# A change to a kernel

A Trainium2 kernel in Tile. Each change is traced through the code before it is run; then its result is given, and at the end why.

## The inputs

From the reference program:

~~~python
kernel_name = 'mk_recurrent_d1_jaxref_r4_78e0d2'
~~~

The reference program's inputs, by name, type and shape:

~~~text
L0_attn_x: float32 [8, 512, 512]
L0_attn_Wq: float32 [512, 512]
L0_attn_Wk: float32 [512, 512]
L0_attn_Wv: float32 [512, 512]
L0_attn_Wo: float32 [512, 512]
L0_attn_Wg1: float32 [512, 32]
L0_attn_Wg2: float32 [32, 512]
L0_attn_norm_weight: float32 [512]
L0_ffn_gate_w: float32 [16, 512]
L0_ffn_Wg: float32 [16, 512, 128]
L0_ffn_Wu: float32 [16, 512, 128]
L0_ffn_Wd: float32 [16, 128, 512]
L0_ffn_sWg: float32 [512, 128]
L0_ffn_sWu: float32 [512, 128]
L0_ffn_sWd: float32 [128, 512]
L0_ffn_shared_gate_w: float32 [512, 1]
~~~

## The kernel

This version passes the check below. Parts that the changes do not touch are left out, as marked.

~~~python
from contextlib import ExitStack, contextmanager, nullcontext
import numpy as np
import concourse.bass as bass
import concourse.tile as tile
from concourse import mybir
from concourse._compat import with_exitstack
from concourse.ap import dram_disjoint_views
F32 = mybir.dt.float32
F16 = mybir.dt.float16
I32 = mybir.dt.int32
U32 = mybir.dt.uint32
AF = mybir.ActivationFunctionType
ALU = mybir.AluOpType
AX = mybir.AxisListType
P = 128
B, N, D = 8, 512, 512
H, HD = 16, 32
G, HG = 4, 4
C = 128
NC = N // C
NT = B * NC
KC = D // P
E, F, TOPK = 16, 128, 4
EA = E + 1
RK = HD
Q = 32
LN_EPS, RMS_EPS = 1e-5, 1e-6
BASE = 10000.0
NB = (B * N * TOPK + E * (P - 1)) // P
WE = KC * 2 * F + D
TMP = 4
FIRST = 2
NBQ = -(-NB // 4)
QUAD = 4
GROUP = 16
SWAP = [(i + HD // 2) % HD for i in range(HD)]
def shape_constants():
# ... lines 38 to 44 left out
    dq = np.exp(lam[:, None] * (i[None, :] + f(1.0)))
    c["dq"] = np.repeat(dq.reshape(G, HG, 1, C), HD, axis=2).reshape(G, P, C).transpose(1, 0, 2)
    c["dk"] = np.exp(lam[None, :] * (f(C) - f(1.0) - i[:, None]))
    lc = np.exp(lam * f(C))
    c["lamc"] = np.repeat(lc.reshape(G, HG, 1), HD, axis=2).reshape(G, P).T
    half = HD // 2
    theta = (f(BASE) ** (f(-2.0) * np.arange(half, dtype=f) / f(HD))).astype(f)
    ang = (np.arange(N, dtype=f)[None, :] * theta[:, None]).astype(f)
    c["cos"] = np.tile(np.cos(ang), (2 * HG, 1))
    c["sin"] = np.tile(np.concatenate([-np.sin(ang), np.sin(ang)], axis=0), (HG, 1))
    c["ident"] = np.eye(P)
    sel = np.zeros((P, H - HG + Q))
    exp = np.zeros((H, G, P))
# ... lines 58 to 62 left out
    c["four"] = np.tile(np.eye(Q), (P // Q, P // Q))
    c["fold"] = np.tile(np.eye(Q)[:, :EA], (P // Q, 1))
    c["tri"] = np.triu(np.ones((P, P)), 1)
    c["iota_e"] = np.tile(np.arange(E), (P, 1))
    c["reset"] = np.tile((np.arange(NT) > 0)[None], (P, E)).reshape(P, E * NT)
    out = {k: np.ascontiguousarray(v.reshape(P, -1), dtype=f) for k, v in c.items()}
    out["exp"] = exp.reshape(H, D).astype(f)
    out["iota_b"] = (np.arange(P, dtype=f)[:, None] // Q * NBQ + np.arange(NBQ, dtype=f)).astype(f)
    out["whole"] = np.tile(np.arange(NB), (P, 1)).astype(np.float16)
    out["token"] = (
        np.arange(NT)[None, :] * P + np.arange(P)[:, None] - B * N // 2).astype(np.float16)
    return out
@with_exitstack
def tile_block(ctx: ExitStack, tc: tile.TileContext, a: dict, out: bass.AP):
    nc = tc.nc
    PSUM = bass.MemoryType.PSUM
    x = a["x"]
    dram = ctx.enter_context(tc.tile_pool(name="dram", bufs=1, space=bass.MemoryType.DRAM))
    const = ctx.enter_context(tc.tile_pool(name="const", bufs=1))
    pp = ctx.enter_context(tc.tile_pool(name="pp", bufs=1, space=PSUM))
    def bank(tag, name):
        return pp.tile([P, 512], F32, tag=tag, name=name, bufs={"a": 4, "k": 1, "m": 1, "d": 2}[tag])
    xn_d = dram.tile([B * N, D + E], F32, name="xn_d", tag="xn_d")
    xT_d = [dram.tile([P, KC * N], F32, name=f"xT_d{b}", tag=f"xT_d{b}") for b in range(B)]
    sh_d = [dram.tile([N, D], F32, name=f"sh_d{b}", tag=f"sh_d{b}") for b in range(B)]
    s_d = [dram.tile([N, D], F32, name=f"s_d{b}", tag=f"s_d{b}") for b in range(FIRST)]
    y_d = dram.tile([NB * P, D], F32, name="y_d", tag="y_d")
    def load(pool, name, shape, dt=F32):
        t = pool.tile(shape, dt, tag=name, name=name, bufs=1)
        flat = t if len(shape) == 2 else t.rearrange(
            "p a b -> p (a b)" if len(shape) == 3 else "p a b c -> p (a b c)")
        nc.sync.dma_start(flat, a[name])
        return t
    def load_w(pool, name):
        t = pool.tile([P, KC, D], F32, tag=name, name=name, bufs=1)
        nc.sync.dma_start(t, a[name].rearrange("(k p) n -> p k n", p=P))
        return t
    root = const.tile([P, 1], F32, tag="root", name="root")
    nc.vector.memset(root, -0.5)
    eps_rms = const.tile([P, 1], F32, tag="eps_rms", name="eps_rms")
    nc.vector.memset(eps_rms, RMS_EPS)
# ... lines 104 to 107 left out
    att = ctx.enter_context(tc.tile_pool(name="att", bufs=1, side="left"))
    scr1 = left.enter_context(tc.tile_pool(name="scr1", bufs=1, side="left"))
    p1 = right.enter_context(tc.tile_pool(name="p1", bufs=1, side="right"))
    xs_of = {}
    def load_x(b):
        t = p1.tile([P, NC, D], F32, tag="x", name=f"x_{b}", bufs=3)
        rows = x[b].rearrange("(t p) d -> p t d", p=P)
        for ts in [slice(i, i + 1) for i in range(NC)] if b == 0 else [slice(0, NC)]:
            nc.sync.dma_start(t[:, ts, :], rows[:, ts, :])
        xs_of[b] = t
    load_x(0)
    ident = load(const, "ident", [P, P])
    rt_w = load(p1, "rt_w", [P, KC, Q])
    fold = load(p1, "fold", [P, EA])
    load_x(1)
    sw = p1.tile([P, WE], F32, tag="sw", name="sw", bufs=1)
    nc.sync.dma_start(sw, a["experts"][:, E, :])
    iota_e = load(p1, "iota_e", [P, E])
    tri = load(p1, "tri", [P, P])
    reset = load(p1, "reset", [P, E * NT])
    token = load(const, "token", [P, NT], F16)
    whole = load(const, "whole", [P, NB], F16)
    iota_b = load(p1, "iota_b", [P, NBQ])
    ones = p1.tile([P, P], F32, tag="ones", name="ones")
    nc.vector.memset(ones, 1.0)
    load_x(2)
    wv = load_w(const, "wv")
    wg1 = load(const, "wg1", [P, KC, Q])
    wg2 = load(const, "wg2", [P, P])
    four = load(const, "four", [P, P])
# ... lines 138 to 149 left out
    w4 = p1.tile([P, NT, TOPK], F32, tag="w4", name="w4")
    posi = const.tile([P, TOPK, NT], I32, tag="posi", name="posi")
    sp = const.tile([P, 2, TOPK * NT], F16, tag="slot", name="sp")
    eoff = const.tile([P, 2, NBQ], I32, tag="eoff", name="eoff")
    def of_block(what, i):
        return eoff[i // NBQ * Q : i // NBQ * Q + 1, what, i % NBQ : i % NBQ + 1]
    idx = p1.tile([P, TOPK, NT], F32, tag="idx", name="idx")
    last_pe = []
    @contextmanager
    def on_pe():
        with tc.issue_after(last_pe[-1]) if last_pe else nullcontext():
            yield
        traced = nc.cur_bb.bb.instructions
        last_pe.append(next(
            i for i in reversed(traced) if i.engine == mybir.EngineType.PE))
    def behind(engine):
        last = next(
            (i for i in reversed(nc.cur_bb.bb.instructions) if i.engine == engine), None)
        return tc.issue_after(last) if last else nullcontext()
    POOL, DVE, ACT = (
        mybir.EngineType.Pool, mybir.EngineType.DVE, mybir.EngineType.Activation)
    xT_of, xT1_of, plT_of, lg_of, h1_of, sg_of = ({} for _ in range(6))
    oh = p1.tile([P, TOPK, E, NT], F32, tag="oh", name="oh")
    mask = p1.tile([P, E, NT], F32, tag="mask", name="mask")
    def norm(b):
        xs = xs_of[b]
        mv = p1.tile([P, NC, 2], F32, tag="mv", name=f"mv_{b}", bufs=2)
        rstd = p1.tile([P, NC], F32, tag="rstd", name=f"rstd_{b}", bufs=2)
        tiles = [slice(t, t + 1) for t in range(NC)] if b == 0 else [slice(0, NC)]
        def stand(engine):
            return behind(engine) if b < 2 else nullcontext()
        def center(ts):
            for t in range(ts.start, ts.stop):
                with stand(DVE):
                    nc.vector.tensor_scalar(
                        xs[:, t, :], xs[:, t, :], mv[:, t, 0:1], rstd[:, t : t + 1],
                        ALU.subtract, ALU.mult)
        for i, ts in enumerate(tiles):
            for t in range(ts.start, ts.stop):
                st = p1.tile([P, 6], F32, tag="st", name=f"st_{b}_{t}", bufs=4)
                with stand(DVE):
                    nc.vector.bn_stats(st, xs[:, t, :])
                with stand(DVE):
                    nc.vector.bn_aggr(mv[:, t, :], st)
            with stand(POOL):
                nc.gpsimd.tensor_scalar(rstd[:, ts], mv[:, ts, 1], LN_EPS, None, ALU.add)
            with stand(POOL):
                nc.gpsimd.tensor_tensor(
                    rstd[:, ts], rstd[:, ts],
                    root.to_broadcast([P, ts.stop - ts.start]), ALU.pow)
            if i:
                center(tiles[i - 1])
        center(tiles[-1])
        nc.sync.dma_start(
            xn_d[b * N : (b + 1) * N, :D].rearrange("(t p) d -> p t d", p=P), xs)
    def turn(b):
        xs = xs_of.pop(b)
        if b:
            xT = p1.tile([P, KC, N], F32, tag="xT1", name=f"xT1_{b}", bufs=2)
        else:
            xT = xT_of[b] = att.tile([P, KC, N], F32, tag="xT", name=f"xT_{b}", bufs=1)
        xT1_of[b] = xT
        for t in range(NC):
            ps = bank("a", f"psT_{b}_{t}")
            with on_pe():
                for k in range(KC):
                    nc.tensor.transpose(
                        ps[:, k * P : (k + 1) * P], xs[:, t, k * P : (k + 1) * P], ident)
            nc.scalar.copy(
                xT[:, :, t * P : (t + 1) * P], ps.rearrange("p (k n) -> p k n", n=P))
        if b:
            nc.sync.dma_start(xT_d[b], xT.rearrange("p k n -> p (k n)"))
    def route_1(b):
        plT = bank("a", f"plT_{b}")
        with on_pe():
            for k in range(KC):
                nc.tensor.matmul(
                    plT[k * Q : (k + 1) * Q, :], lhsT=rt_w[:, k, :], rhs=xT1_of[b][:, k, :],
                    start=True, stop=True)
        lT = p1.tile([P, N], F32, tag="lT", name=f"lT_{b}", bufs=1)
        nc.vector.tensor_copy(lT, plT)
        plT_of[b] = lT
    def route_2(b):
        lT = plT_of.pop(b)
        pl = bank("a", f"pl_{b}")
        with on_pe():
            for t in range(NC):
                nc.tensor.matmul(
                    pl[:, t * EA : (t + 1) * EA], lhsT=lT[:, t * P : (t + 1) * P], rhs=fold,
                    start=True, stop=True)
        lg = p1.tile([P, NC, EA], F32, tag="lg", name=f"lg_{b}", bufs=2)
        nc.vector.tensor_copy(lg.rearrange("p t e -> p (t e)"), pl[:, : NC * EA])
        sg = p1.tile([P, NC], F32, tag="sg", name=f"sg_{b}", bufs=2)
        nc.scalar.activation(sg, lg[:, :, E], AF.Sigmoid)
        sg_of[b] = sg
        mx = p1.tile([P, NC, 8], F32, tag="mx", name=f"mx_{b}", bufs=2)
        ix = p1.tile([P, NC, 8], U32, tag="ix", name=f"ix_{b}", bufs=2)
# ... lines 247 to 252 left out
        e4 = p1.tile([P, NC, TOPK], F32, tag="e4", name=f"e4_{b}", bufs=2)
# ... lines 254 to 256 left out
        den = p1.tile([P, NC], F32, tag="den", name=f"den_{b}", bufs=2)
        nc.vector.tensor_reduce(den, e4, axis=AX.X, op=ALU.add)
        nc.vector.reciprocal(den, den)
        nc.vector.tensor_tensor(
            w4[:, bt, :], e4, den.unsqueeze(2).to_broadcast([P, NC, TOPK]), ALU.mult)
        for q in range(TOPK):
            nc.vector.tensor_tensor(
                oh[:, q, :, bt], idx[:, q, bt].unsqueeze(1).to_broadcast([P, E, NC]),
                iota_e.unsqueeze(2).to_broadcast([P, E, NC]), ALU.is_equal)
        for q in range(1, TOPK):
            nc.vector.tensor_tensor(
                mask[:, :, bt], mask[:, :, bt] if q > 1 else oh[:, 0, :, bt], oh[:, q, :, bt],
                ALU.add)
    def share_1(b):
        pg = bank("m", f"pg_{b}")
        pu = bank("d", f"pu_{b}")
        for ps, o in ((pg, 0), (pu, F)):
            with on_pe():
                for k in range(KC):
                    nc.tensor.matmul(
                        ps, lhsT=sw[:, k * 2 * F + o : k * 2 * F + o + F],
                        rhs=xT1_of[b][:, k, :], start=(k == 0), stop=(k == KC - 1))
        sl = p1.tile([P, N], F32, tag="sl", name=f"sl_{b}", bufs=2)
        nc.scalar.activation(sl, pg, AF.Silu)
        h = p1.tile([P, N], F32, tag="h1", name=f"h1_{b}", bufs=2)
        nc.vector.tensor_tensor(h, sl, pu, ALU.mult)
        h1_of[b] = h
    def share_2(b):
        h, sg = h1_of.pop(b), sg_of.pop(b)
        xT1_of.pop(b)
        sh = p1.tile([P, NC, D], F32, tag="sh1", name=f"sh1_{b}", bufs=2)
        for t in range(NC):
            py = bank("dmaa"[t], f"pys_{b}_{t}")
            with on_pe():
                nc.tensor.matmul(
                    py, lhsT=h[:, t * P : (t + 1) * P], rhs=sw[:, KC * 2 * F :],
                    start=True, stop=True)
            if t % 2:
                nc.vector.tensor_scalar(sh[:, t, :], py, sg[:, t : t + 1], None, ALU.mult)
            else:
                nc.scalar.activation(sh[:, t, :], py, AF.Copy, scale=sg[:, t : t + 1])
        nc.sync.dma_start(sh_d[b].rearrange("(t p) d -> p t d", p=P), sh)
    def sort():
        wt = p1.tile([P, NT, E], F32, tag="h1", name="wt", bufs=2)
        wr = p1.tile([P, NT, E], F32, tag="sl", name="wr", bufs=2)
        for r in range(TOPK):
            nc.gpsimd.tensor_tensor(
                wr if r else wt, oh[:, r].rearrange("p e t -> p t e"),
                w4[:, :, r : r + 1].to_broadcast([P, NT, E]), ALU.mult)
            if r:
                nc.gpsimd.tensor_tensor(wt, wt, wr, ALU.add)
        nc.sync.dma_start(xn_d[:, D:].rearrange("(t p) e -> p t e", p=P), wt)
        mf = mask.rearrange("p e t -> p (e t)")
        total = p1.tile([P, E * NT], F32, tag="lT", name="total", bufs=1)
        at = p1.tile([P, E, NT], F32, tag="at", name="at")
        af = at.rearrange("p e t -> p (e t)")
        for to, by, name in ((total, ones, "total"), (af, tri, "before")):
            ps = bank("a", f"p{name}")
            with on_pe():
                nc.tensor.matmul(ps, lhsT=by, rhs=mf, start=True, stop=True)
            nc.scalar.copy(to, ps)
        yield
        incl = p1.tile([P, E, NT], F32, tag="incl", name="incl")
        fl = incl.rearrange("p e t -> p (e t)")
        with behind(DVE):
            nc.vector.tensor_tensor_scan(fl, reset, total, 0.0, ALU.mult, ALU.add)
        ci = p1.tile([P, E], I32, tag="ci", name="ci")
        with behind(DVE):
            nc.vector.tensor_scalar(ci, incl[:, :, NT - 1], float(P - 1), None, ALU.add)
        with behind(DVE):
            nc.vector.tensor_scalar(ci, ci, 7, None, ALU.logical_shift_right)
        nb = p1.tile([P, E], F32, tag="nb", name="nb")
        with behind(DVE):
            nc.vector.tensor_copy(nb, ci)
        end = p1.tile([P, E], F32, tag="end", name="end")
        with behind(DVE):
            nc.vector.tensor_tensor_scan(end, ones[:, :E], nb, 0.0, ALU.mult, ALU.add)
        with behind(DVE):
            nc.vector.tensor_tensor(nb, end, nb, ALU.subtract)
        with behind(DVE):
            nc.vector.tensor_scalar(nb, nb, float(P), None, ALU.mult)
        yield
        with behind(DVE):
# ... lines 340 to 342 left out
        with behind(DVE):
            nc.vector.tensor_tensor(at, at, nb.unsqueeze(2).to_broadcast([P, E, NT]), ALU.add)
        yield
        oa = p1.tile([P, TOPK, E, NT], F32, tag="x", name="oa", bufs=3)
        pos = p1.tile([P, TOPK, NT], F32, tag="pos", name="pos")
        bl = p1.tile([P, 2, TOPK, NT], I32, tag="bl", name="bl")
        for r in range(TOPK):
            with behind(DVE):
                nc.vector.tensor_tensor(oa[:, r], oh[:, r], at, ALU.mult)
            with behind(DVE):
                nc.vector.tensor_reduce(
                    pos[:, r], oa[:, r].rearrange("p e t -> p t e"), axis=AX.X, op=ALU.add)
            with behind(DVE):
                nc.vector.tensor_copy(posi[:, r], pos[:, r])
# ... lines 357 to 364 left out
        cm = p1.tile([P, NBQ, E], F32, tag="xT1", name="cm", bufs=2)
# ... lines 366 to 369 left out
        ef = p1.tile([P, NBQ], F32, tag="ef", name="ef")
        with behind(DVE):
            nc.vector.tensor_reduce(ef, cm, axis=AX.X, op=ALU.add)
        with behind(DVE):
            nc.vector.tensor_scalar(eoff[:, 0], ef, float(E - 1), float(WE), ALU.min, ALU.mult)
        with behind(DVE):
            nc.vector.tensor_scalar(eoff[:, 1], ef, float(E - 1), float(D), ALU.min, ALU.add)
        yield
    def table(room):
        acc = room[:, :NB]
        free = [2 * NB + 2]
        half = room.bitcast(F16)
        quads = GROUP // QUAD
        def part(*shape):
            n = int(np.prod(shape))
            free[0] += n
            flat = half[:, free[0] - n : free[0]]
            return flat.rearrange("p (q j) -> p q j", j=QUAD) if len(shape) == 2 else (
                flat.rearrange("p (u q j) -> p u q j", u=quads, j=QUAD))
        count = part(NB, QUAD)
        nc.scalar.copy(count, whole.unsqueeze(2).to_broadcast([P, NB, QUAD]))
        homes = [(part(quads, P, QUAD), part(quads, NB, QUAD)) for _ in range(2)]
        def rows(of, n):
            return of.rearrange("p (u j) -> p u j", j=QUAD).unsqueeze(2).to_broadcast(
                [P, of.shape[-1] // QUAD, n, QUAD])
        def make(i):
            place, block = homes[i // GROUP % 2]
            for u in range(0, quads, 2):
                us = slice(u, u + 2)
                lists = slice(i + u * QUAD, i + (u + 2) * QUAD)
                first = lists.start % NT
                def counts(n):
                    return count[:, :n].unsqueeze(1).to_broadcast([P, 2, n, QUAD])
                nc.vector.tensor_tensor(
                    place[:, us], counts(P), rows(sp[:, 0, lists], P), ALU.is_equal)
                nc.vector.tensor_tensor(
                    place[:, us], place[:, us], rows(token[:, first : first + 2 * QUAD], P),
                    ALU.mult)
                nc.vector.tensor_tensor(
                    block[:, us], counts(NB), rows(sp[:, 1, lists], NB), ALU.is_equal)
        make(0)
        yield
        for i in range(0, TOPK * NT, GROUP):
            if i + GROUP < TOPK * NT:
                make(i + GROUP)
            yield
            place, block = homes[i // GROUP % 2]
            pn = bank("a", f"pn_{i}")
            for some in ((0, 5), (5, 10), (10, GROUP)):
                with on_pe():
                    for j in range(*some):
                        nc.tensor.matmul(
                            pn[:, :NB], lhsT=place[:, j // QUAD, :, j % QUAD],
                            rhs=block[:, j // QUAD, :, j % QUAD], start=(j == 0),
                            stop=(j == GROUP - 1))
                if some[1] == GROUP:
                    if i:
                        nc.vector.tensor_tensor(acc, acc, pn[:, :NB], ALU.add)
                    else:
                        nc.vector.tensor_copy(acc, pn[:, :NB])
                yield
        t = const.tile([P, NB], I32, tag="slot", name="slot")
# ... lines 432 to 434 left out
    def home(b):
        return other[0] if other and (b - FIRST) % 2 else att
    def load_xT(b):
        xT = home(b).tile([P, KC, N], F32, tag="xT", name=f"xT_{b}", bufs=1)
        nc.sync.dma_start(xT.rearrange("p k n -> p (k n)"), xT_d[b])
        xT_of[b] = xT
    slots = []
# ... lines 442 to 444 left out
    def value(b, t):
        if t == 0:
            v_of[b] = att.tile([P, NC, D], F32, tag="v", name=f"v_{b}", bufs=2)
        pv = bank("d" if t % 2 else "m", f"pv_{b}_{t}")
        for k in range(KC):
            with on_pe():
                nc.tensor.matmul(
                    pv, lhsT=xT_of[b][:, k, t * P : (t + 1) * P], rhs=wv[:, k, :],
                    start=(k == 0), stop=(k == KC - 1))
            between[0]()
        nc.scalar.copy(v_of[b][:, t, :], pv)
    def gate_1(b):
        pg1 = bank("a", f"pg1_{b}")
        with on_pe():
            for k in range(KC):
                nc.tensor.matmul(
                    pg1[k * Q : (k + 1) * Q, :], lhsT=wg1[:, k, :], rhs=xT_of[b][:, k, :],
                    start=True, stop=True)
        g1_of[b] = att.tile([P, N], F32, tag="tmp", name=f"g1_{b}", bufs=TMP)
        nc.vector.tensor_copy(g1_of[b], pg1)
    def gate_2(b):
        pf = bank("a", f"pf_{b}")
        with on_pe():
            nc.tensor.matmul(pf, lhsT=four, rhs=g1_of[b], start=True, stop=True)
        g1_of[b] = att.tile([P, N], F32, tag="tmp", name=f"g2_{b}", bufs=TMP)
        nc.vector.tensor_copy(g1_of[b], pf)
    def gate_3(b):
        on_of[b] = home(b).tile([P, G, N], F32, tag="on", name=f"on_{b}", bufs=1)
        g1 = g1_of.pop(b)
        p2s = [bank("a", f"p2_{b}_{g}") for g in range(G)]
        with on_pe():
            for g in range(G):
                gq = slice(g * Q, (g + 1) * Q)
                nc.tensor.matmul(
                    p2s[g], lhsT=wg2[gq, :], rhs=g1[gq, :], start=True, stop=True)
        for g in range(G):
            nc.scalar.activation(on_of[b][:, g, :], p2s[g], AF.Sigmoid)
    def rotated(b, g, n, w):
# ... lines 483 to 489 left out
        s = att.tile([P, N], F32, tag="tmp", name=f"s{n}_{b}_{g}", bufs=TMP)
        nc.scalar.activation(s, ps, AF.Silu)
        w_ = att.tile([P, N], F32, tag="tmp", name=f"sw{n}_{b}_{g}", bufs=TMP)
        nc.vector.stream_shuffle(w_, s, SWAP)
        r = att.tile([P, N], F32, tag=f"{n}T", name=f"{n}T_{b}_{g}", bufs=2)
# ... lines 495 to 498 left out
    def key(b, g):
        kT_of[g] = rotated(b, g, "k", wk)
    def query(b, g):
        qT_of[g] = rotated(b, g, "q", wq)
    def by_token(b, g):
        pk = bank("k", f"pk_{b}_{g}")
        with on_pe():
            for c in range(NC - 1):
                nc.tensor.transpose(
                    pk[:, c * P : (c + 1) * P], kT_of[g][:, c * C : (c + 1) * C], ident)
        kd = scr[0].tile([P, NC - 1, HG, HD], F32, tag="kd", name=f"kd_{b}_{g}")
        nc.vector.tensor_tensor(
            kd, pk[:, : (NC - 1) * P].rearrange("p (c h d) -> p c h d", c=NC - 1, d=HD),
            dk[:, g * HG : (g + 1) * HG].unsqueeze(1).unsqueeze(3).to_broadcast(
                [P, NC - 1, HG, HD]), ALU.mult)
        kd_of[g] = pk[:, (NC - 1) * P :], kd
    def scores(b, g):
# ... lines 516 to 523 left out
        kT, qT = kT_of.pop(g), qT_of.pop(g)
# ... lines 525 to 533 left out
        st = scr[0].tile([P, NC - 1, HD], F32, tag="state", name=f"state_{b}_{g}")
# ... lines 535 to 540 left out
        qd = scr[0].tile([P, NC - 1, C], F32, tag="qd", name=f"qd_{b}_{g}")
# ... lines 542 to 545 left out
        for j in range(HG):
            s = scr[0].tile([P, NC, C], F32, tag="sc", name=f"sc_{b}_{g}_{j}", bufs=4)
# ... lines 548 to 569 left out
    def squares(b):
        pr = bank("a", f"pr_{b}")
        for g in range(G):
            sq = scr[0].tile([P, N], F32, tag="sc", name=f"sq_{b}_{g}", bufs=4)
# ... lines 574 to 579 left out
        rs = att.tile([P, C], F32, tag="tmp", name=f"rs_{b}", bufs=TMP)
# ... lines 581 to 597 left out
    def project(b, t):
        pw = bank("d", f"pw_{b}_{t}")
        with on_pe():
            for g in range(G):
                nc.tensor.matmul(
                    pw, lhsT=on_of[b][:, g, t * P : (t + 1) * P], rhs=wo[:, g, :],
                    start=(g == 0), stop=(g == G - 1))
        return pw
    def enter(b, step=lambda: None):
        key(b, 0)
        step()
        query(b, 0)
        step()
        key(b, 1)
        step()
        by_token(b, 0)
        query(b, 1)
        step()
    def sequence(b, step, projected, before=None, defer=False, also=lambda: None):
        n = b + 1
        def project_tiles(q, ts):
            if q is not None:
                for t in ts:
                    projected(q, t, project(q, t))
        fill = ([0], [1], [2], [3], [], [], [], [])
        for g in range(G):
            scores(b, g)
            step()
            if g + 2 < G:
                key(b, g + 2)
            else:
                value(n, 2 * (g - 2))
            if g == 0 and b not in on_of:
                gate_3(b)
            if g + 1 < G:
# ... lines 633 to 635 left out
            if g + 2 < G:
                query(b, g + 2)
                if g + 3 == G and n not in xT_of:
                    load_xT(n)
            elif defer:
# ... lines 641 to 644 left out
            if fill[2 * g + 1] == [NC - 1]:
                on_of.pop(before, None)
            output(b, g)
            step()
        v_of.pop(b)
        if n == FIRST:
            gate_1(n)
# ... lines 652 to 654 left out
            gate_2(n)
            return
        if defer:
            gate_3(n)
# ... lines 659 to 671 left out
        also()
        if not defer:
            for gate, half in ((gate_1, [0, 1]), (gate_2, [2, 3])):
                gate(n)
                project_tiles(b, half)
                also()
            on_of.pop(b)
        step()
    def last_sequence(b, step, projected, before):
        pbs_of, sums = {}, []
        def squares_of(g):
            sq = scr[0].tile([P, N], F32, tag="sq", name=f"sq_{b}_{g}", bufs=2)
            nc.scalar.activation(sq, on_of[b][:, g, :], AF.Square)
            pr = bank("k" if g + 1 == G else "a", f"pr_{b}_{g}")
            with on_pe():
                for c in range(NC):
                    nc.tensor.matmul(
                        pr[c * Q : (c + 1) * Q, :C], lhsT=sel[:, H - HG - g * HG :][:, :Q],
                        rhs=sq[:, c * C : (c + 1) * C], start=True, stop=True)
            rs = att.tile([P, C], F32, tag="tmp", name=f"rs_{b}_{g}", bufs=TMP)
            nc.scalar.activation(rs, pr[:, :C], AF.Sqrt, bias=eps_rms, scale=1.0)
            nc.vector.reciprocal(rs, rs)
            rs_of[g] = rs
        def normed_of(g):
            rs = rs_of.pop(g)
            pbs = [bank(tag, f"pb_{b}_{g}_{c}")
                   for c, tag in enumerate("mddk" if g + 1 == G else "aaaa")]
            with on_pe():
                for c in range(NC):
                    cq = slice(c * Q, c * Q + H)
                    nc.tensor.matmul(
                        pbs[c][:, :C], lhsT=wge[cq, g * P : (g + 1) * P], rhs=rs[cq, :],
                        start=True, stop=True)
            for c in range(NC):
                oc = on_of[b][:, g, c * C : (c + 1) * C]
                nc.vector.tensor_tensor(oc, oc, pbs[c][:, :C], ALU.mult)
        def add_up(t, groups):
            if t == len(sums):
                sums.append(bank("a", f"pw_{b}_{t}"))
            with on_pe():
                for g in groups:
                    nc.tensor.matmul(
                        sums[t], lhsT=on_of[b][:, g, t * P : (t + 1) * P], rhs=wo[:, g, :],
                        start=(g == 0), stop=(g == G - 1))
        def project_before(t):
            projected(before, t, project(before, t))
# ... lines 718 to 740 left out
        step()
        add_up(2, (0, 1))
        add_up(0, (2,))
        add_up(1, (2,))
        normed_of(G - 1)
        step()
        add_up(3, (0, 1, 2))
        add_up(2, (2,))
        for t in range(NC):
            add_up(t, (3,))
            projected(b, t, sums[t])
        step()
    def spill(b, t, pw):
        s = att.tile([P, D], F32, tag="tmp", name=f"so_{b}_{t}", bufs=TMP)
        nc.scalar.copy(s, pw)
        nc.sync.dma_start(s_d[b][t * P : (t + 1) * P, :], s)
    def first():
        for b in range(B):
            if b + 3 < B:
                load_x(b + 3)
            route_1(b)
            yield
            share_1(b)
            yield
            if b + 2 < B:
                norm(b + 2)
            if b + 1 < B:
                turn(b + 1)
                yield
            route_2(b)
            yield
            share_2(b)
            yield
        next(sorting)
    sorting = sort()
    norm(0)
    turn(0)
    norm(1)
    pieces = first()
    for _ in range(5):
        next(pieces)
    for g in range(G):
        nc.vector.tensor_scalar(wo[:, g, :], wo[:, g, :], nw[:, g : g + 1], None, ALU.mult)
    given = 0
    def along():
        nonlocal given
        given += 9
        while given >= 5:
            given -= 5
            next(pieces, None)
# ... lines 791 to 799 left out
    for _ in sorting:
        pass
    right.close()
    exps = right.enter_context(
        tc.tile_pool(name="exps", bufs=1, side="right", reuse_waits="tile"))
    wexp = exps.tile([P, EA - 1, WE], F32, tag="wexp", name="wexp")
    wflat = wexp.rearrange("p e w -> p (e w)")
    LATE = 4
    for e in range(E - LATE):
        nc.sync.dma_start(wexp[:, e, :], a["experts"][:, e, :])
    filling = table(wflat[:, (E - LATE) * WE :])
    next(filling)
    between[0] = lambda: next(filling, None)
    sequence(1, lambda: None, spill)
    for _ in filling:
        pass
    between[0] = lambda: None
    slot = slots[0]
    for e in range(E - LATE, E):
        nc.sync.dma_start(wexp[:, e, :], a["experts"][:, e, :])
    left.close()
    blkp = left.enter_context(
        tc.tile_pool(name="blkp", bufs=1, side="left", reuse_waits="tile"))
    xg_of, xt_of, off_of, h_of, hT_of, done, gone = {}, {}, {}, {}, {}, [], []
    def gather(i):
        xg = blkp.tile([P, D + E], F32, tag="xg", name=f"xg_{i}", bufs=5)
        nc.gpsimd.indirect_dma_start(
            out=xg, out_offset=None, in_=xn_d,
            in_offset=bass.IndirectOffsetOnAxis(ap=slot[:, i : i + 1], axis=0))
        xg_of[i] = xg
    def transpose_x(i):
        with tc.issue_after(done[-1]) if done else nullcontext():
            _, (off_of[i],) = nc.values_load_multi_w_load_instructions(
                of_block(0, i), engines=[mybir.EngineType.PE], min_val=0,
                max_val=(E - 1) * WE, bass_reorder=False,
                skip_runtime_bounds_check_because="sort() takes the minimum with the last place")
        xg = xg_of[i]
        pt = bank("a", f"pt_{i}")
        for k in range(KC):
            nc.tensor.transpose(
                pt[:, k * P : (k + 1) * P], xg[:, k * P : (k + 1) * P], ident)
        xt = att.tile([P, KC, P], F32, tag="qT" if i % 2 else "kT", name=f"xt_{i}", bufs=2)
        nc.scalar.copy(xt.rearrange("p k t -> p (k t)"), pt)
        xt_of[i] = xt
    def gate_up(i):
        off = off_of[i]
        xt = xt_of.pop(i)
        pg = bank("k" if i % 2 else "m", f"pgu_{i}")
        for k in range(KC):
            nc.tensor.matmul(
                pg[:, : 2 * F], lhsT=xt[:, k, :], rhs=wflat[:, bass.ds(off + k * 2 * F, 2 * F)],
                start=(k == 0), stop=(k == KC - 1))
        sl = blkp.tile([P, F], F32, tag="sl", name=f"slb_{i}")
        nc.scalar.activation(sl, pg[:, :F], AF.Silu)
        nc.vector.tensor_tensor(sl, sl, pg[:, F : 2 * F], ALU.mult)
        h_of[i] = sl
    def transpose_h(i):
        ph = bank("a", f"ph_{i}")
        done.append(nc.tensor.transpose(ph[:, :P], h_of.pop(i), ident).ins)
        hT = blkp.tile([F, P], F32, tag="hT", name=f"hT_{i}")
        nc.vector.tensor_copy(hT, ph[:, :P])
        hT_of[i] = hT
    def down(i):
        py = bank("d", f"py_{i}")
        nc.tensor.matmul(
            py, lhsT=hT_of.pop(i), rhs=wflat[:, bass.ds(off_of.pop(i) + KC * 2 * F, D)],
            start=True, stop=True)
        with tc.issue_after(gone[-1]) if gone else nullcontext():
            _, (at,) = nc.values_load_multi_w_load_instructions(
                of_block(1, i), engines=[mybir.EngineType.DVE], min_val=D,
                max_val=D + E - 1, bass_reorder=False,
                skip_runtime_bounds_check_because="sort() takes the minimum with the last place")
        y = att.tile([P, D], F32, tag="tmp", name=f"y_{i}", bufs=TMP)
        gone.append(nc.vector.tensor_scalar(
            y, py, xg_of.pop(i)[:, bass.ds(at, 1)], None, ALU.mult).ins)
        nc.sync.dma_start(y_d[i * P : (i + 1) * P, :], y)
    for i in range(3):
        gather(i)
    for t in range(NC):
        spill(FIRST - 1, t, project(FIRST - 1, t))
        if t in (1, 2):
            transpose_x(t - 1)
    on_of.pop(FIRST - 1)
    for i in range(NB + 1):
        if i < NB:
            gate_up(i)
        if i == 2:
            gate_3(FIRST)
        if i + 2 < NB:
            transpose_x(i + 2)
        if i + 3 < NB:
            gather(i + 3)
        if i:
            down(i - 1)
        if i < NB:
            transpose_h(i)
    left.close()
    right.close()
    scr2 = left.enter_context(
        tc.tile_pool(name="scr2", bufs=1, side="left", reuse_waits="tile"))
    comb = right.enter_context(
        tc.tile_pool(name="comb", bufs=1, side="right", reuse_waits="tile"))
    def mixture(b, t):
        g = b * NC + t
        m = comb.tile([P, D], F32, tag="m", name=f"m_{b}_{t}", bufs=12)
        nc.sync.dma_start(m, sh_d[b][t * P : (t + 1) * P, :])
        s = None
        if b < FIRST:
            s = comb.tile([P, D], F32, tag="s", name=f"s_{b}_{t}", bufs=4)
            nc.sync.dma_start(s, s_d[b][t * P : (t + 1) * P, :])
        ys = []
        for r in range(TOPK):
            yg = comb.tile([P, D], F32, tag="yg", name=f"yg_{b}_{t}_{r}", bufs=14)
            with behind(POOL):
                nc.gpsimd.indirect_dma_start(
                    out=yg, out_offset=None, in_=y_d,
                    in_offset=bass.IndirectOffsetOnAxis(ap=posi[:, r, g : g + 1], axis=0))
            ys.append(yg)
            yield
        with behind(POOL):
            nc.gpsimd.tensor_tensor(ys[0], ys[0], ys[1], ALU.add)
        yield
        with behind(POOL):
            nc.gpsimd.tensor_tensor(ys[2], ys[2], ys[3], ALU.add)
        with behind(DVE):
            nc.vector.tensor_tensor(m, m, ys[0], ALU.add)
# ... lines 926 to 931 left out
        yield
        if s is not None:
            last(b, t, m, s)
        else:
            m_of[b, t] = m
    def last(b, t, m, s):
        xo = comb.tile([P, D], F32, tag="xo", name=f"xo_{b}_{t}", bufs=4)
        nc.sync.dma_start(xo, x[b, t * P : (t + 1) * P, :])
        with behind(DVE):
            nc.vector.tensor_tensor(m, m, s, ALU.mult)
        if b + 1 == B and t % 2:
            with behind(DVE):
                nc.vector.tensor_tensor(xo, xo, m, ALU.add)
        else:
            with behind(POOL):
                nc.gpsimd.tensor_tensor(xo, xo, m, ALU.add)
        nc.sync.dma_start(out[b, t * P : (t + 1) * P, :], xo)
    m_of, active, steps = {}, [], [0, 0]
    waiting = [(q, t) for q in range(FIRST) for t in range(NC)]
# ... lines 951 to 955 left out
    def advance():
        if steps[1] < len(tiles) and steps[0] * 5 >= steps[1] * 11:
            active.append(mixture(*tiles[steps[1]]))
            steps[1] += 1
        steps[0] += 1
        order = active[:]
        while order:
            f = order.pop(0)
            if next(f, f) is f:
                active.remove(f)
            order.reverse()
    def finish(b, t, pw):
        while (b, t) not in m_of:
            advance()
        last(b, t, m_of.pop((b, t)), pw)
    scr[0] = scr2
    other.append(comb)
    enter(FIRST)
    for b in range(FIRST, B):
        if b + 1 < B:
            load_xT(b + 1)
            sequence(b, advance, finish, b - 1 if b > FIRST else None, True)
        else:
            last_sequence(b, advance, finish, b - 1)
    while active or steps[1] < len(tiles):
        advance()
    right.close()
# ... lines 983 to 987 left out
):
    import concourse.bacc as bacc
    from concourse.bass_utils import run_bass_kernel_spmd
    def arr(v):
        return np.asarray(v)
    def by_rows(w):
        w = arr(w)
        lead = w.shape[:-2]
        return np.moveaxis(w.reshape(*lead, KC, P, F), -3, -2)
    def side_by_side(g, u, d):
        gu = np.concatenate([by_rows(g), by_rows(u)], axis=-1)
        return np.concatenate([gu.reshape(*gu.shape[:-2], KC * 2 * F), arr(d)], axis=-1)
    routed = side_by_side(L0_ffn_Wg, L0_ffn_Wu, L0_ffn_Wd)
    shared = side_by_side(L0_ffn_sWg, L0_ffn_sWu, L0_ffn_sWd)
    experts = np.concatenate([routed, shared[None]], axis=0).transpose(1, 0, 2)
    rt = np.zeros((D, Q), dtype=np.float32)
    rt[:, :E] = arr(L0_ffn_gate_w).T
    rt[:, E:EA] = arr(L0_ffn_shared_gate_w)
    given = {
        "x": arr(L0_attn_x), "wq": arr(L0_attn_Wq), "wk": arr(L0_attn_Wk), "wv": arr(L0_attn_Wv),
        "wo": arr(L0_attn_Wo),
        "nw": arr(L0_attn_norm_weight).reshape(G, P).T,
        "rt_w": rt.reshape(KC, P, Q).transpose(1, 0, 2).reshape(P, KC * Q),
        "experts": experts,
        **shape_constants(),
    }
    given["wg1"] = arr(L0_attn_Wg1).reshape(KC, P, RK).transpose(1, 0, 2).reshape(P, KC * RK)
    given["wg2"] = arr(L0_attn_Wg2).reshape(RK, G, P).transpose(1, 0, 2).reshape(G * RK, P)
    wge = np.zeros((P // Q, Q, D), dtype=np.float32)
    wge[:, :H] = given.pop("exp")
    given["wge"] = wge.reshape(P, D)
    nc = bacc.Bacc("TRN2", target_bir_lowering=False, num_devices=1)
    arrays, aps = {}, {}
    for name, v in given.items():
        v = np.ascontiguousarray(v)
        arrays[f"in_{name}"] = v
        aps[name] = nc.dram_tensor(
            f"in_{name}", v.shape, mybir.dt.from_np(v.dtype), kind="ExternalInput").ap()
    out = nc.dram_tensor("out_0", (B, N, D), F32, kind="ExternalOutput").ap()
    with tile.TileContext(nc) as tc:
        tile_block(tc, aps, out)
    r = run_bass_kernel_spmd(nc, [arrays], core_ids=[0])
    return r.results[0]["out_0"]
~~~

## The check

Each version is built for the chip and then run in the instruction-level simulator with its race detector on. The run must end, and the outputs must be finite and agree with the reference within bounds. A version can fail by a data race, a semaphore race, a deadlock, NaN or inf, wrong values, a read of memory that it has not written, or a refusal by the build. The simulator fills memory that was never written with NaN and refuses most reads of bytes that still belong to an earlier tile. Tile gives a tile its slot at its first write; tiles of one tag take their slots in the order in which the code first writes them, while other ready work may be reordered; a deadlock over slots is found when the kernel is built. The race detector takes semaphore waits and drains, with what follows from them, as order. Queue order serves between TensorE's matmuls and transposes, except in the row-tile case below; on another engine it does not order a compute instruction's write after an earlier compute instruction's read, whatever the distance. It also counts as data races, when nothing orders them, two engines on one PSUM bank and 32-partition quadrant, reads included; two matmuls from different row tiles of one tiling mode into one bank and quadrant; and two Pool instructions in which different Q7 cores both read or both write the same 16 partitions, the cores being counted from each operand's start partition. A wait on an engine's compute instruction covers its earlier compute instructions. Most reads of SBUF or PSUM bytes last written under another tensor's name are refused, padding included.

## Change 1, to the kernel above

~~~diff
--- before.py
+++ after.py
@@ -9,6 +9,7 @@
 F16 = mybir.dt.float16
 I32 = mybir.dt.int32
 U32 = mybir.dt.uint32
+U16 = mybir.dt.uint16
 AF = mybir.ActivationFunctionType
 ALU = mybir.AluOpType
 AX = mybir.AxisListType
@@ -200,10 +201,19 @@
             if i:
                 center(tiles[i - 1])
         center(tiles[-1])
-        nc.sync.dma_start(
-            xn_d[b * N : (b + 1) * N, :D].rearrange("(t p) d -> p t d", p=P), xs)
+    def halves(b):
+        xs = xs_of[b]
+        for t in range(NC):
+            hs = p1.tile([P, D], F32, tag="hs", name=f"hs_{b}_{t}", bufs=3)
+            with behind(POOL):
+                nc.gpsimd.tensor_copy(
+                    hs.bitcast(U16).rearrange("p (h d) -> p h d", h=2),
+                    xs[:, t, :].bitcast(U16).rearrange("p (d h) -> p h d", h=2))
+            g = b * NC + t
+            nc.sync.dma_start(xn_d[g * P : (g + 1) * P, :D], hs)
+        xs_of.pop(b)
     def turn(b):
-        xs = xs_of.pop(b)
+        xs = xs_of[b]
         if b:
             xT = p1.tile([P, KC, N], F32, tag="xT1", name=f"xT1_{b}", bufs=2)
         else:
@@ -284,18 +294,18 @@
     def share_2(b):
         h, sg = h1_of.pop(b), sg_of.pop(b)
         xT1_of.pop(b)
-        sh = p1.tile([P, NC, D], F32, tag="sh1", name=f"sh1_{b}", bufs=2)
         for t in range(NC):
+            sh = p1.tile([P, D], F32, tag="sh1", name=f"sh1_{b}_{t}", bufs=5)
             py = bank("dmaa"[t], f"pys_{b}_{t}")
             with on_pe():
                 nc.tensor.matmul(
                     py, lhsT=h[:, t * P : (t + 1) * P], rhs=sw[:, KC * 2 * F :],
                     start=True, stop=True)
             if t % 2:
-                nc.vector.tensor_scalar(sh[:, t, :], py, sg[:, t : t + 1], None, ALU.mult)
+                nc.vector.tensor_scalar(sh, py, sg[:, t : t + 1], None, ALU.mult)
             else:
-                nc.scalar.activation(sh[:, t, :], py, AF.Copy, scale=sg[:, t : t + 1])
-        nc.sync.dma_start(sh_d[b].rearrange("(t p) d -> p t d", p=P), sh)
+                nc.scalar.activation(sh, py, AF.Copy, scale=sg[:, t : t + 1])
+            nc.sync.dma_start(sh_d[b][t * P : (t + 1) * P, :], sh)
     def sort():
         wt = p1.tile([P, NT, E], F32, tag="h1", name="wt", bufs=2)
         wr = p1.tile([P, NT, E], F32, tag="sl", name="wr", bufs=2)
@@ -756,6 +766,7 @@
         nc.sync.dma_start(s_d[b][t * P : (t + 1) * P, :], s)
     def first():
         for b in range(B):
+            halves(b)
             if b + 3 < B:
                 load_x(b + 3)
             route_1(b)
@@ -820,28 +831,37 @@
     left.close()
     blkp = left.enter_context(
         tc.tile_pool(name="blkp", bufs=1, side="left", reuse_waits="tile"))
-    xg_of, xt_of, off_of, h_of, hT_of, done, gone = {}, {}, {}, {}, {}, [], []
+    ROW = D + E
+    more = att.tile([P, NC, D], F32, tag="v", name="more", bufs=2).rearrange("p t d -> p (t d)")
+    homes = [blkp.tile([P, ROW], F32, tag=f"xg{j}", name=f"xg{j}") for j in range(4)]
+    homes += [more[:, j * ROW : (j + 1) * ROW] for j in range(3)]
+    pl_of, xt_of, off_of, h_of, hT_of, done, gone = {}, {}, {}, {}, {}, [], []
+    def row(i):
+        return homes[i % len(homes)]
     def gather(i):
-        xg = blkp.tile([P, D + E], F32, tag="xg", name=f"xg_{i}", bufs=5)
-        nc.gpsimd.indirect_dma_start(
-            out=xg, out_offset=None, in_=xn_d,
-            in_offset=bass.IndirectOffsetOnAxis(ap=slot[:, i : i + 1], axis=0))
-        xg_of[i] = xg
-    def transpose_x(i):
+        if i < NB:
+            nc.gpsimd.indirect_dma_start(
+                out=row(i), out_offset=None, in_=xn_d,
+                in_offset=bass.IndirectOffsetOnAxis(ap=slot[:, i : i + 1], axis=0))
+    def turn_rows(i):
+        if i < NB:
+            pl_of[i] = att.tile([P, 2 * KC, P], U16, tag="kT", name=f"pl_{i}", bufs=2)
+            nc.sync.dma_start_transpose(pl_of[i], row(i)[:, :D].bitcast(U16))
+    def join(i):
+        if i < NB:
+            xt = att.tile([P, KC, P], F32, tag="qT", name=f"xt_{i}", bufs=2)
+            nc.scalar.copy(
+                xt.rearrange("p k t -> p (k t)").bitcast(U16).rearrange("p (n h) -> p h n", h=2),
+                pl_of.pop(i).rearrange("p (h k) t -> p h (k t)", h=2))
+            xt_of[i] = xt
+    def gate_up(i):
+        if not 0 <= i < NB:
+            return
         with tc.issue_after(done[-1]) if done else nullcontext():
             _, (off_of[i],) = nc.values_load_multi_w_load_instructions(
                 of_block(0, i), engines=[mybir.EngineType.PE], min_val=0,
                 max_val=(E - 1) * WE, bass_reorder=False,
                 skip_runtime_bounds_check_because="sort() takes the minimum with the last place")
-        xg = xg_of[i]
-        pt = bank("a", f"pt_{i}")
-        for k in range(KC):
-            nc.tensor.transpose(
-                pt[:, k * P : (k + 1) * P], xg[:, k * P : (k + 1) * P], ident)
-        xt = att.tile([P, KC, P], F32, tag="qT" if i % 2 else "kT", name=f"xt_{i}", bufs=2)
-        nc.scalar.copy(xt.rearrange("p k t -> p (k t)"), pt)
-        xt_of[i] = xt
-    def gate_up(i):
         off = off_of[i]
         xt = xt_of.pop(i)
         pg = bank("k" if i % 2 else "m", f"pgu_{i}")
@@ -849,17 +869,21 @@
             nc.tensor.matmul(
                 pg[:, : 2 * F], lhsT=xt[:, k, :], rhs=wflat[:, bass.ds(off + k * 2 * F, 2 * F)],
                 start=(k == 0), stop=(k == KC - 1))
-        sl = blkp.tile([P, F], F32, tag="sl", name=f"slb_{i}")
+        sl = blkp.tile([P, F], F32, tag="sl", name=f"slb_{i}", bufs=2)
         nc.scalar.activation(sl, pg[:, :F], AF.Silu)
         nc.vector.tensor_tensor(sl, sl, pg[:, F : 2 * F], ALU.mult)
         h_of[i] = sl
     def transpose_h(i):
+        if not 0 <= i < NB:
+            return
         ph = bank("a", f"ph_{i}")
         done.append(nc.tensor.transpose(ph[:, :P], h_of.pop(i), ident).ins)
-        hT = blkp.tile([F, P], F32, tag="hT", name=f"hT_{i}")
+        hT = blkp.tile([F, P], F32, tag="hT", name=f"hT_{i}", bufs=2)
         nc.vector.tensor_copy(hT, ph[:, :P])
         hT_of[i] = hT
     def down(i):
+        if not 0 <= i < NB:
+            return
         py = bank("d", f"py_{i}")
         nc.tensor.matmul(
             py, lhsT=hT_of.pop(i), rhs=wflat[:, bass.ds(off_of.pop(i) + KC * 2 * F, D)],
@@ -871,28 +895,26 @@
                 skip_runtime_bounds_check_because="sort() takes the minimum with the last place")
         y = att.tile([P, D], F32, tag="tmp", name=f"y_{i}", bufs=TMP)
         gone.append(nc.vector.tensor_scalar(
-            y, py, xg_of.pop(i)[:, bass.ds(at, 1)], None, ALU.mult).ins)
+            y, py, row(i)[:, bass.ds(at, 1)], None, ALU.mult).ins)
         nc.sync.dma_start(y_d[i * P : (i + 1) * P, :], y)
-    for i in range(3):
+    for i in range(4):
         gather(i)
     for t in range(NC):
         spill(FIRST - 1, t, project(FIRST - 1, t))
-        if t in (1, 2):
-            transpose_x(t - 1)
+        if t < 2:
+            turn_rows(t)
+        elif t == 2:
+            join(0)
     on_of.pop(FIRST - 1)
-    for i in range(NB + 1):
-        if i < NB:
-            gate_up(i)
+    for i in range(NB + 2):
+        turn_rows(i + 2)
+        gate_up(i)
         if i == 2:
             gate_3(FIRST)
-        if i + 2 < NB:
-            transpose_x(i + 2)
-        if i + 3 < NB:
-            gather(i + 3)
-        if i:
-            down(i - 1)
-        if i < NB:
-            transpose_h(i)
+        join(i + 1)
+        transpose_h(i - 1)
+        down(i - 2)
+        gather(i + 4)
     left.close()
     right.close()
     scr2 = left.enter_context(
~~~

### Trace

1. The hunks, in order.
 - `U16` is added.
 - `norm` loses its store to `xn_d`. New `halves(b)` writes tag "hs" (p1, 3 × 2 KiB) on Pool, stores it to `xn_d[..., :D]`, and pops `xs_of`. `turn` no longer pops.
 - `share_2`: "sh1" goes from 2 × 8 KiB to 5 × 2 KiB, with four stores per sequence.
 - `first` calls `halves(b)` at the head of each trip.
 - Expert phase: seven fixed row homes (four in `blkp`, three inside `more`, att tag "v"). `gather` writes a home, `turn_rows` does a DMA transpose into "kT", and `join` interleaves on ScalarE into "qT".
 - The offset load moves into `gate_up`. "sl" and "hT" take two buffers.
 - The main loop runs NB + 2 trips with new lags.

2. Layout through the data path. A normalized row has 512 fp32 = 1024 u16. `"p (d h) -> p h d"` on the source against `"p (h d) -> p h d"` on `hs` puts the 512 low halves first, then the 512 high halves. `pl` is [128, 8, 128]: column block c = h·4 + k, and element [p, c, t] is u16 column c·128 + p of row t. `join` reads `(h k) t -> p h (k t)` and writes `(n h) -> p h n` with n = k·128 + t. Word n therefore gets its low half at the even place and its high half at the odd place. That rebuilds x[t, k·128 + p], which is the `xt[:, k, :]` that `gate_up` needs. Pool and ScalarE copies of u16 to u16 are exact: 65535 is below 2^24, so even a pass through fp32 would keep them. The values agree.

3. Does anything else read `xn_d[:, :D]` as plain fp32? The printed readers are `gather` alone. `down` reads only column `at`, from 512 to 527, which `sort` writes from `wt` unchanged. No printed reader sees the split halves as numbers.

4. Life of `xs_of`. `turn(0)` runs before `first`; trip 0 then does `halves(0)`, which pops 0, and `load_x(3)`. `turn(1)` falls in trip 0 and `halves(1)` in trip 1. Last: `turn(7)` in trip 6, `halves(7)` in trip 7. Tag "x" has 3 slots. x_3 takes x_0's slot after `halves(0)` has been traced, so the load waits for a reader that precedes it. `oa` comes after all eight. `hs` with 3 slots waits only on its own store. `behind(POOL)` ties each copy to an earlier Pool instruction, so no cycle forms.

5. Pool neighbours of the new copies: the `norm` operations and the `sort` multiplies and adds, all starting at partition 0. Core k therefore owns the same 16 partitions in each. `halves` reads `xs` after the DVE `center`, a cross-engine dependence through one tile, which Tile turns into a wait. This is not a Pool race.

6. Space in p1: hs adds 6144 bytes and sh1 falls from 16384 to 10240, a change of zero. In `blkp`: before, 5 × 2112 + 512 + 512 = 11584; after, 4 × 2112 + 1024 + 1024 = 10496. att gains no tag; `pl` is 8 × 128 × 2 = 2048 bytes, the "kT" size, and `xt` is 2048.

7. Is tag "v" free for `more`? `value(n, ...)` in `sequence(1)` fills v_2, which stays live for `sequence(2)`. v_1 is popped in `sequence(1)`. With two slots, `more` takes v_1's slot at `gather(4)`, and v_3 is first written in `sequence(2)`, after the last accessor of `more`. Three rows need 3 × 528 = 1584 of 2048 columns. No cycle.

8. Row homes. `gather(0..3)` come first. Trip 0: `turn_rows(2)`, `gate_up(0)`, `join(1)`, `gather(4)` into `more`. Trip 2: `turn_rows(4)`, `gate_up(2)`, `gate_3(2)`, `join(3)`, `transpose_h(1)`, `down(0)`, `gather(6)`. Trip 3: `gather(7)` reuses home 0 after `down(0)`. Middle trip 70: `gather(74)` reuses the home of 67, whose `down` was in trip 69. NB = 18416 // 128 = 143. Trip 144 does `down(142)`, and the guards close the rest. Each read finds a written row under the same tensor's name.

9. Slots in the new pipeline. pl: at trip i, `turn_rows(i + 2)` needs the slot of pl_i, freed by `join(i)` in trip i − 1. xt: `join(i + 1)` needs xt_{i−1}, consumed by `gate_up(i − 1)`. sl: sl_{i+2} needs `transpose_h(i)`, traced in trip i + 1. hT: hT_{i+1} sits beside hT_i, which `down(i)` reads in the same trip. "tmp" holds g2_2 until `gate_3` at trip 2; the three others serve the spills. Each wait is for something traced earlier.

10. PSUM. The "a" banks lose `pt`; `ph` and the four of `gate_3` remain. "m"/"k" alternate one pgu each and "d" alternates py. The stationary operands of `gate_up`, `transpose_h` and `down` use all 128 partitions, so no row-tile pair is added. Registers: `off_of` holds i, i−1 and i−2, no more than before.

11. Is the transposing DMA legal? The Trainium skill's DMA page asks for HWDGE, an SBUF destination, a 2-byte dtype, a partition count that is a multiple of 16, and 32-byte alignment. `nc.sync` is HWDGE, the type is u16, there are 128 partitions, and a row is 2112 = 66 × 32 bytes, so the homes in `more` keep alignment too. All transposes go on one stream, the SP queue, so the corruption which that page warns of for two streams has no second stream here. Whether the builder takes the three-dimensional destination is not shown, nor whether its dtype test lets uint16 through beside bf16 and fp16.

12. Can reinterpreted bits be taken for NaN? `hs` is stored and gathered as F32 although its words are pairs of low halves, then pairs of high halves. About one word in 256 of the low part has an all-ones exponent, so NaN patterns pass through the store and gather. A same-dtype DMA copies bytes, and no arithmetic instruction reads these words as F32: `turn_rows` takes them as u16, `down` only the tail. The values survive; a finiteness test applied to DMA data would be the one way this fails. The check as stated speaks of finite outputs, so this stays a risk, not a finding.

13. `share_2`: each `sh` is written by one engine and stored alone. `mixture` reads `sh_d[b]` rows by DMA after those stores, through the same DRAM tile. Five slots against four per sequence only allow overlap.

14. Weighing. Orders, slots, space and index algebra close, and no fault is certain. The riskiest new access is the SBUF-to-SBUF transpose `dma_start_transpose(pl_of[i], row(i)[:, :D].bitcast(U16))`; its alignment and single queue close what can be seen. Behind it stand the F32-typed DMA of NaN-like words (E) and a builder refusal (H). Parts of `sequence`, `sort` and `mixture` are left out; the verdict rests on the printed lines. The forecast is that the version passes.

Verdict before the run: it passes the check (chance of passing: 62 in 100).

### Result

The version produced NaN or inf.

~~~text
NonfiniteError: hs_0_0_237 has 115 nan elements, 0.17547607421875%
~~~

## Trying a fix

Step 12 found this. `hs_0_0_237` is the F32 tile of sequence 0, row tile 0: 115 of its 128 × 512 = 65536 words are 0.1755%. The split bits need an integer dtype in `hs`, `xn_d` and all seven gather homes, with F32 only for the weights.

~~~diff
--- before.py
+++ after.py
@@ -84,5 +84,5 @@
     def bank(tag, name):
         return pp.tile([P, 512], F32, tag=tag, name=name, bufs={"a": 4, "k": 1, "m": 1, "d": 2}[tag])
-    xn_d = dram.tile([B * N, D + E], F32, name="xn_d", tag="xn_d")
+    xn_d = dram.tile([B * N, D + E], I32, name="xn_d", tag="xn_d")
     xT_d = [dram.tile([P, KC * N], F32, name=f"xT_d{b}", tag=f"xT_d{b}") for b in range(B)]
     sh_d = [dram.tile([N, D], F32, name=f"sh_d{b}", tag=f"sh_d{b}") for b in range(B)]
@@ -205,5 +205,5 @@
         xs = xs_of[b]
         for t in range(NC):
-            hs = p1.tile([P, D], F32, tag="hs", name=f"hs_{b}_{t}", bufs=3)
+            hs = p1.tile([P, D], I32, tag="hs", name=f"hs_{b}_{t}", bufs=3)
             with behind(POOL):
                 nc.gpsimd.tensor_copy(
@@ -316,5 +316,6 @@
             if r:
                 nc.gpsimd.tensor_tensor(wt, wt, wr, ALU.add)
-        nc.sync.dma_start(xn_d[:, D:].rearrange("(t p) e -> p t e", p=P), wt)
+        nc.sync.dma_start(
+            xn_d[:, D:].rearrange("(t p) e -> p t e", p=P), wt.bitcast(I32))
         mf = mask.rearrange("p e t -> p (e t)")
         total = p1.tile([P, E * NT], F32, tag="lT", name="total", bufs=1)
@@ -833,6 +834,6 @@
         tc.tile_pool(name="blkp", bufs=1, side="left", reuse_waits="tile"))
     ROW = D + E
-    more = att.tile([P, NC, D], F32, tag="v", name="more", bufs=2).rearrange("p t d -> p (t d)")
-    homes = [blkp.tile([P, ROW], F32, tag=f"xg{j}", name=f"xg{j}") for j in range(4)]
+    more = att.tile([P, NC, D], I32, tag="v", name="more", bufs=2).rearrange("p t d -> p (t d)")
+    homes = [blkp.tile([P, ROW], I32, tag=f"xg{j}", name=f"xg{j}") for j in range(4)]
     homes += [more[:, j * ROW : (j + 1) * ROW] for j in range(3)]
     pl_of, xt_of, off_of, h_of, hT_of, done, gone = {}, {}, {}, {}, {}, [], []
@@ -896,5 +897,5 @@
         y = att.tile([P, D], F32, tag="tmp", name=f"y_{i}", bufs=TMP)
         gone.append(nc.vector.tensor_scalar(
-            y, py, row(i)[:, bass.ds(at, 1)], None, ALU.mult).ins)
+            y, py, row(i).bitcast(F32)[:, bass.ds(at, 1)], None, ALU.mult).ins)
         nc.sync.dma_start(y_d[i * P : (i + 1) * P, :], y)
     for i in range(4):
~~~

Every tensor that holds split halves is now integer, so no word of them can count as NaN, and both ends of each DMA share I32, so bytes move without a cast. Sizes, slots and offsets stay. New risks are the dynamic column slice on a bitcast view and the indirect DMA in I32. The transposing DMA, with its three-dimensional U16 destination, has not been proven by the failed run and may hide a second fault. Chance of passing: 72 in 100.

The patched version passed the check.

The run confirms that integer tensors carry the split bits to `join` and that `row(i).bitcast(F32)[:, bass.ds(at, 1)]` reads the weight column. "Step 12 found this" goes too far: it says "a risk, not a finding". "Both ends of each DMA share I32" is also too wide: the transposing DMA has U16 at both ends, and there too no cast takes place. The same bytes move as before, so the patch quiets the check and gives up nothing. No run tested `xn_d` or the homes apart from `hs`; the patched version was not run on a chip.

## Why change 1 failed

This check applies to intermediate bits the dtype of the view through which an instruction or a DMA reads them, and the store reads `hs` as F32. Before the change `norm` stored `xs` whole, so every word was a finite number. No number was wrong afterwards either. Nothing shown says that a chip would alter such words in the Pool copy or in a plain DMA: the Trainium skill's DMA page gives memcpy as the default descriptor operation, and its SBUF page reports GpSimd uint16 copies matching byte for byte. The failing version on a chip: not run.

The trace in hindsight. Step 12 reached the place and the right rate, then let it go with "The check as stated speaks of finite outputs". That misread the check, which lists "NaN or inf" as a failure of its own besides asking for finite outputs. The step named a finiteness test "applied to DMA data" as the one way to fail. The message does not say whether the copy or the store tripped the test, but the code does: the copy reads `xs` through a U16 view, and the store is the first to read `hs` as F32. Multiplying the rate by the 32768 low-half words of one tile gives about 128 NaN patterns in the very first tile, so the event was near certain on every schedule and not "a risk". Step 14's "no fault is certain" fails with it.

Step 14's other risk, a builder refusal of the transposing DMA, is answered by the runs: the failing version was built with its uint16 transpose into the three-dimensional `pl_of` tile, since its error names data that only a simulated run produces, and the patched version ran it with right values. The sums in steps 6, 8 and 11 hold.

To carry over. When an instruction or a DMA reads split or reordered bits through a view of a float type, ask what those bits mean in that type and estimate how many fall on NaN patterns, because this check tests operands read as F32 for finite values, not only the outputs.
